# A change to a kernel

A Trainium2 kernel in raw Bass. Each change is traced through the code before it is run; then its result is given, and at the end why.

## The inputs

From the reference program:

~~~python
kernel_name = 'mk_flamingo_gated_d4_seqx_r8_b9ae39'
~~~

The reference program's inputs, by name, type and shape:

~~~text
x: float32 [8, 56, 128]
ctx_1024: float32 [8, 1500, 128]
mask_BxS2_ff1: float32 [8, 1500]
mask_BxS2_bk0: bool [8, 1500]
g_xattn: float32 [4]
g_ffn: float32 [4]
L0_xattn_wq: float32 [128, 128]
L0_xattn_wk: float32 [128, 128]
L0_xattn_wv: float32 [128, 128]
L0_xattn_ln_gamma: float32 [128]
L0_xattn_ln_beta: float32 [128]
L0_xattn_dense_w: float32 [128, 128]
L0_xattn_dense_b: float32 [128]
L0_ffn_w_gate: float32 [512, 128]
L0_ffn_w_up: float32 [512, 128]
L0_ffn_w_down: float32 [128, 512]
L1_xattn_q_w: float32 [128, 128]
L1_xattn_q_b: float32 [128]
L1_xattn_k_w: float32 [128, 128]
L1_xattn_k_b: float32 [128]
L1_xattn_v_w: float32 [128, 128]
L1_xattn_v_b: float32 [128]
L1_xattn_o_w: float32 [128, 128]
L1_xattn_o_b: float32 [128]
L1_ffn_router_w: float32 [16, 128]
L1_ffn_gate_up_w: float32 [16, 128, 256]
L1_ffn_down_w: float32 [16, 128, 128]
L1_ffn_shared_gate_w: float32 [256, 128]
L1_ffn_shared_up_w: float32 [256, 128]
L1_ffn_shared_down_w: float32 [128, 256]
L2_xattn_ln_x_w: float32 [128]
L2_xattn_ln_x_b: float32 [128]
L2_xattn_ln_l_w: float32 [128]
L2_xattn_ln_l_b: float32 [128]
L2_xattn_Wq: float32 [128, 512]
L2_xattn_Wkv: float32 [128, 1024]
L2_xattn_q_scale: float32 [64]
L2_xattn_k_scale: float32 [64]
L2_xattn_Wo: float32 [512, 128]
L2_xattn_ln_o_w: float32 [128]
L2_xattn_ln_o_b: float32 [128]
L2_ffn_w1: float32 [512, 128]
L2_ffn_b1: float32 [512]
L2_ffn_w2: float32 [128, 512]
L2_ffn_b2: float32 [128]
L2_ffn_gamma: float32 [128]
L2_ffn_beta: float32 [128]
L3_xattn_Wv: float32 [128, 128]
L3_xattn_Wk: float32 [128, 128]
L3_xattn_Wq: float32 [128, 128]
L3_xattn_Wo: float32 [128, 128]
L3_xattn_bo: float32 [128]
L3_ffn_gate_w: float32 [8, 128]
L3_ffn_gate_up_w: float32 [8, 1024, 128]
L3_ffn_down_w: float32 [8, 128, 512]
~~~

## The kernel

This version passes the check below. Parts that the changes do not touch are left out, as marked.

~~~python
from contextlib import ExitStack, contextmanager
import numpy as np
import concourse.bass as bass
from concourse import mybir
F32 = mybir.dt.float32
F16 = mybir.dt.float16
BF16 = mybir.dt.bfloat16
U8 = mybir.dt.uint8
ALU = mybir.AluOpType
ACT = mybir.ActivationFunctionType
AX = mybir.AxisListType
D = 128
B = 8
S = 56
N = B * S
NT = 4
TT = N // NT
C = 1500
KT = 12
KP = C // KT
CL = C + S
SP = 64
H16, HD16 = 16, 8
H8, HD8 = 8, 64
I2 = H8 * HD8
FF = 512
E1 = 18
E3 = 8
MAGIC = 12582912.0
NEG = -1e30
CST = {}
# ... lines 32 to 38 stand in the diff
SLOT_HEAD = [4 * g + 2 * r + a for r in range(2) for g in range(4) for a in range(2)]
def constants():
    c = np.zeros((D, CST_N), np.float32)
    def put(name, a):
        a = np.asarray(a, np.float32)
        c[:a.shape[0], CST[name][0]:CST[name][1]] = a.reshape(a.shape[0], -1)
    f = np.arange(D)
    put("ident", np.eye(D))
    put("blk", f[:, None] // HD16 == f[None, :] // HD16)
    keys = np.arange(SP)[None, :]
    causal = np.where((keys > np.arange(SP)[:, None]) | (keys >= S), NEG, 0.0)
    put("causal", np.concatenate([causal, causal]))
    half = HD16 // 2
    freqs = np.float32(1.0) / np.float32(10000.0) ** (np.arange(half, dtype=np.float32) / np.float32(half))
    ang = np.tile(np.arange(S, dtype=np.float32), B)[None, :] * freqs[f % half][:, None]
    cos, sin = np.cos(ang), np.sin(ang)
    put("cosk", cos)
    put("sink", sin)
    put("cosq", cos * np.float32(HD16 ** -0.5))
    put("sinq", sin * np.float32(HD16 ** -0.5))
    rot = np.zeros((D, D))
    for i in f:
        if i % HD16 < half:
            rot[i + half, i] = -1.0
        else:
            rot[i - half, i] = 1.0
    put("rot", rot)
# ... lines 66 to 82 stand in the diff
    put("denB", den_b)
    put("rank", np.tile(16.0 - np.arange(16), (D, 1)))
    put("gmask", f[:, None] // 32 == np.arange(4)[None, :])
    sel = np.zeros((D, 2, 4, D), np.float16)
    for g in range(4):
        for hh in range(4):
            for d in range(HD16):
                src = (4 * g + hh) * 8 + d
# ... lines 91 to 98 stand in the diff
L1_LOADS = 5
# ... lines 100 to 106 stand in the diff
class Chain:
    def __init__(self, eng, sem):
        self.eng, self.sem, self.n, self.turns = eng, sem, 0, None
    def step(self, ins):
        ins.then_inc(self.sem, 1)
        self.n += 1
    def sync(self):
        self.eng.wait_ge(self.sem, self.n if self.turns is None else self.turns + self.n)
    def link(self, ins):
        self.step(ins)
        self.sync()
    @contextmanager
    def loop(self, i, per_turn, turns):
        before = self.n
        self.turns = i * per_turn
        yield
        assert self.n - before == per_turn, self.n - before
        self.turns = None
        self.n = before + per_turn * turns
class Count:
    def __init__(self, eng, sem):
        self.eng, self.sem, self.n = eng, sem, 0
# ... lines 129 to 134 stand in the diff
    ctx = ExitStack()
    with ctx:
        def sb(name, shape, dt=F32):
            return ctx.enter_context(nc.sbuf_tensor(name, shape, dt))[tuple(slice(0, n) for n in shape)]
        def sem(name):
            return ctx.enter_context(nc.semaphore(name))
        d_cln = nc.dram_tensor("d_cln", (B, KP, KT * D), F32).ap()
        d_clnT = nc.dram_tensor("d_clnT", (B, D, 2, C), F16).ap()
        d_k3 = nc.dram_tensor("d_k3", (B, 4, 4, 24, C), F16).ap()
        d_v3 = nc.dram_tensor("d_v3", (B, KP, KT * 192), F32).ap()
        d_att = nc.dram_tensor("d_att", (B, H16, S, HD16), F32).ap()
# ... lines 146 to 148 left out
        ps = ctx.enter_context(nc.psum_tensor("ps", [128, 8, 512], F32))
# ... lines 150 to 182 left out
        def cs(name, rows=D):
            a, b = CST[name]
            return cst[0:rows, a:b]
        ident = cs("ident")
        def spread(name, rows=TT, n=NT):
# ... lines 188 to 190 left out
        at = [0]
        def carve(shape, dt=F32):
            n = int(np.prod(shape[1:]))
            words = n if dt == F32 else (n + 1) // 2
            a = arena[0:shape[0], at[0]:at[0] + words]
            at[0] += words
            assert at[0] <= ARENA, at[0]
            if dt != F32:
                a = a.bitcast(dt)
            if len(shape) == 2:
                return a
            names = "abcd"[:len(shape) - 1]
            return a.rearrange("p (" + " ".join(names) + ") -> p " + " ".join(names),
                               **dict(zip(names[1:], shape[2:])))
# ... lines 205 to 215 left out
        v3 = [carve([KP, KT, 192]) for _ in range(2)]
# ... lines 217 to 220 left out
        at[0] = 0
# ... lines 222 to 244 left out
        at[0] = big2_at
        psum2 = [carve([KP, N]) for _ in range(2)]
        rden = carve([D, N])
        at[0] = core_end
# ... lines 249 to 270 left out
        at[0] = core_end
        clnT_s = [carve([D, 2, CL], F16) for _ in range(2)]
        cln_s = [carve([KP, KT + 1, D]) for _ in range(2)]
# ... lines 274 to 277 left out
        sscl = [carve([KP, N]) for _ in range(2)]
        pexp = [carve([KP, N]) for _ in range(2)]
        rnl = carve([S, B, H8])
        at[0] = max(at[0], l1_end)
# ... lines 282 to 287 left out
        at[0] = core_end
        kst = [carve([D, 4, C], F16) for _ in range(2)]
        v3s = [carve([KP, KT, 192]) for _ in range(2)]
        q3 = carve([D, 4, N], F16)
        q_hi = carve([D, N], F16)
# ... lines 293 to 301 stand in the diff
        at[0] = core_end
        h3 = [carve([D, 4, N]) for _ in range(2)]
        wh3 = [carve([D, 2, 2 * FF], F16) for _ in range(2)]
# ... lines 305 to 309 left out
        a_ready, v3_ones = sem("first_weights_ready"), sem("l3_value_blocks_set")
# ... lines 311 to 353 left out
        l2_kn = sem("l2_latent_key_norms")
        l2_acc, l2_den = sem("l2_probs_added"), sem("l2_denominators")
        l2_done = sem("l2_batch_done")
# ... lines 357 to 364 stand in the diff
        l3_done = sem("l3_attention_done")
        st_out = sem("out_stored")
        lat_ready, l3_free, out_ready = sem("latents_ready"), sem("l2_memory_free"), sem("out_ready")
        block = ctx.enter_context(nc.Block())
        def batch(t, b):
            names = "abcd"[:len(t.shape) - 2]
            return t[bass.ds(b, 1)].rearrange("o p " + " ".join(names) + " -> (o p) " + " ".join(names))
        k3_in = d_k3.rearrange("n g e (s d) c -> n s (g e) d c", s=3)
        @block.sync
        def _(sp):
            def load_context(b, p):
                src = io["ctx"][bass.ds(b, 1)].rearrange("o (p j) d -> (o p) j d", j=KT)
                sp.dma_start(c_in[p][0:112], src[0:112]).then_inc(ld_c[p], 16)
                sp.dma_start(c_in[p][112:KP], src[112:KP]).then_inc(ld_c[p], 16)
            def load_turned(b, p):
                sp.dma_start(cT[p].rearrange("p j n -> p (j n)"), batch(io["ctxT"], b)).then_inc(ld_t[p], 16)
            n_first = 4
            first = [[(ident, io["cst"][:, 0:D]),
                      (vec[:, 0:n_first, :], io["vec"][0:n_first].unsqueeze(0).broadcast_to([D, n_first, D]))],
                     [(w_k3, io["L3_wkT"]), (w_l0[:, 0, :], io["L0_wk"]), (w_l0[:, 1, :], io["L0_wv"])],
                     [(w_v3, io["L3_wvT"]), (em, io["mask"].rearrange("b (p j) -> p b j", j=KT)), (w_k2, io["L2_wk"])]]
            for k, loads in enumerate(first):
                for dst, src in loads:
                    sp.dma_start(dst, src).then_inc(ld_a[k], 16)
# ... lines 389 to 402 left out
            def store_results(b, p, more=True):
# ... lines 404 to 406 left out
                for s, part in enumerate((k_hi[p], k_lo[p], k_hi[p])):
                    sp.dma_start(k3_in[bass.ds(b, 1), s].rearrange("o h d c -> (o h) d c"), part).then_inc(st[p], 16)
                sp.wait_ge(a_free, a_uses(b) + 3 + 9)
                sp.dma_start(batch(d_v3, b), v3[p].rearrange("p j d -> p (j d)")).then_inc(st[p], 16)
# ... lines 411 to 418 left out
            for dst, src in rest:
                sp.dma_start(dst, src).then_inc(ld_w, 16)
# ... lines 421 to 431 left out
            sp.dma_start(w_l1, io["L1_w"]).then_inc(l1_ld, 16)
            sp.dma_start(w_col1, io["L1_cols"]).then_inc(l1_ld, 16)
            sp.dma_start(w_r1, io["L1_router"]).then_inc(l1_ld, 16)
            for dst, name in ((w_kT2, "L2_wkT"), (w_vT2, "L2_wvT"), (w_o2, "L2_wo"), (w_q2, "L2_wq"),
                              (qk_col, "qk_cols")):
                sp.dma_start(dst, io[name]).then_inc(ld_m, 16)
            def load_experts1(g, p):
                sp.dma_start(wex[p][:, 0:G1 * 3 * D], batch(io["L1_ex"], g)).then_inc(ex_ld[p], 16)
# ... lines 440 to 457 left out
            def load_keys2(b, p):
                sp.dma_start(clnT_s[p][:, :, 0:C], batch(d_clnT, b)).then_inc(l2_ld[p], 16)
                sp.dma_start(clnT_s[p][:, :, C:CL], d_latT[:, :, bass.ds(b * S, S)]).then_inc(l2_ld[p], 16)
# ... lines 461 to 463 left out
                sp.dma_start(cln_s[p][0:S, KT, 0:D], d_lat[bass.ds(b * S, S), :]).then_inc(l2_ld[p], 16)
# ... lines 465 to 471 left out
            with sp.Fori(0, B // 2 - 1) as i:
# ... lines 473 to 476 left out
            def load_keys3(b, p, u):
                src = d_k3[bass.ds(b, 1)].rearrange("o g e r c -> (o e) r g c")
                at = 500 * u
                for hh in range(4):
                    sp.dma_start(kst[p][32 * hh + 8:32 * hh + 32, :, at:at + 500], src[hh, :, :, at:at + 500])\
                        .then_inc(l3_ld[p][u], 16)
            def load_values3(b, p):
                src = batch(d_v3, b).rearrange("p (j d) -> p j d", j=KT)
                sp.dma_start(v3s[p][0:112], src[0:112]).then_inc(l3_ldv[p], 16)
                sp.dma_start(v3s[p][112:KP], src[112:KP]).then_inc(l3_ldv[p], 16)
            sp.wait_ge(l3_free, 1)
# ... lines 488 to 494 stand in the diff
                load_values3(b, b)
            with sp.Fori(0, B // 2 - 1) as i:
                for p in range(2):
                    b = 2 * i + p
                    for u in range(3):
                        sp.wait_ge(l3_s0, KT * b + 4 * (u + 1))
                        sp.wait_ge(l3_s, KT * b + 4 * (u + 1))
                        load_keys3(b + 2, p, u)
                    sp.wait_ge(l3_pv, KT * (b + 1) + 2)
                    load_values3(b + 2, p)
            def load_gate_up3(e, p):
                sp.dma_start(wex[p][:, 0:2 * FF], batch(io["L3_ex"], e)[:, 0:2 * FF]).then_inc(ex_ld[p], 16)
            def load_down3(e, p):
                sp.dma_start(wex[p][:, 2 * FF:], batch(io["L3_ex"], e)[:, 2 * FF:]).then_inc(ex_ldd[p], 16)
# ... lines 509 to 511 left out
            with sp.Fori(0, E3 // 2 - 1) as i:
# ... lines 513 to 522 left out
        def _(pe):
# ... lines 524 to 555 left out
            def context(b, p, loads, first=False):
                pe.wait_ge(ld_t[p], 16 * loads)
# ... lines 558 to 639 left out
            pe.matmul(ps[0:D, 0, 0:N], cs("rot"), k1T, start=True, stop=True).then_inc(l1_kv, 1)
            def head_parity(w, r):
                return w.rearrange("p (h r d) -> p r h d", r=2, d=HD16)[:, r]
            for r in range(2):
                for b in range(B):
                    dst = ps[SP * r:SP * r + S, 2, 64 * b:64 * b + 64]
# ... lines 646 to 650 left out
            pe.matmul(ps[0:D, 1, 0:5], cs("mean"), mw, start=True, stop=True).then_inc(wsum, 1)
# ... lines 652 to 691 left out
            pe.matmul(ps[0:D, 2, 0:N], cs("rot"), q1T[:, 0:N], start=True, stop=True).then_inc(product, 1)
            op.next()
            def scores1(i):
# ... lines 695 to 697 left out
                for e in range(2):
                    at = (2 * i + e) * S
# ... lines 700 to 718 left out
            def turn_out1(i):
# ... lines 720 to 722 left out
                pe.transpose(ps[0:D, 7, 0:D], o1, ident).then_inc(l1_ot, 1)
# ... lines 724 to 750 left out
            def gate_up1(s, loads):
                if s % G1 == 0:
                    pe.wait_ge(ex_ld[s // G1 % 2], 16 * loads)
# ... lines 754 to 797 left out
            def sim2(b, p, t):
                rows, cols = (KP, KP * t) if t < KT else (S, C)
                pe.wait_ge(l2_sc, (KT + 1) * b + t + 1)
                if t == KT:
                    pe.nop().then_inc(pe_passed, 1)
# ... lines 803 to 807 left out
            def pv2(b, p, t):
                rows = KP if t < KT else S
# ... lines 810 to 814 left out
            def denominators2(b, p):
                pe.wait_ge(l2_acc, (KT + 1) * (b + 1) + 2)
                pe.matmul(ps[0:D, 5 + 2 * p, 0:N], cs("mean", KP), psum2[p], start=True, stop=True).then_inc(l2_den, 1)
            def batch2(b, p, loads, first=False, more=True):
                for t in range(KT + 1):
                    if t + 2 <= KT:
                        sim2(b, p, t + 2)
                    elif more:
                        if t + 2 == KT + 1:
                            pe.wait_ge(l2_ld[1 - p], 80 * loads)
# ... lines 825 to 833 left out
            with pe.Fori(1, B // 2 - 1) as i:
# ... lines 835 to 837 left out
            batch2(B - 1, 1, None, more=False)
# ... lines 839 to 849 left out
            pe.matmul(ps[0:D, 1, 0:N], w_q3[:, :], xT, start=True, stop=True).then_inc(product, 1)
            op.next()
            for g in range(4):
# ... lines 853 to 870 stand in the diff
                for g in range(4):
                    for r in range(2):
                        rows = slice(64 * r, 64 * r + 64)
                        mm = pe.matmul(ps[0:KP, 2 * (t % 2) + r, 112 * g:112 * g + 112],
                                       kst[p][rows, g, KP * t:KP * t + KP],
                                       qst3[rows, b:b + 1, g, 2 * r:2 * r + 2, :].rearrange("p o h q -> p (o h q)"),
                                       start=True, stop=True)
                        if r == 0 and g == 3:
                            mm.then_inc(l3_s0, 1)
                mm.then_inc(l3_s, 1)
            def pv3(b, p, t):
                pe.wait_ge(l3_p, KT * b + t + 3)
                for g in range(4):
# ... lines 884 to 927 stand in the diff
            op.next()
            transposes(z, 0)
            op.next()
            by_tokens(xT, w_r3[:, :], 1, cols=E3)
            def gate_up3(e, p, c):
                for m in range(2):
                    at = FF * m + D * c
                    for n, (a, w) in enumerate(((0, 0), (1, 0), (0, 1))):
                        mm = pe.matmul(ps[0:D, 2 + 2 * (c % 2) + m, 0:N], wh3[p][:, w, at:at + D], xTh[:, a, :],
                                       start=(n == 0), stop=(n == 2))
                mm.then_inc(ex_gu, 1)
            def down3(e, p, loads):
                pe.wait_ge(ex_ldd[p], 16 * loads)
# ... lines 941 to 961 left out
        def _(act):
            act.nop().then_inc(a_free, 3)
            act.nop().then_inc(l2_p, 2)
            act.nop().then_inc(l3_p, 2)
# ... lines 966 to 976 left out
            def context(b, p, loads, first=False, more=True):
                if first:
                    deviation(0)
                act.wait_ge(st[p], 96 * loads)
                for u in range(3):
                    act.wait_ge(d_full, 9 * b + 3 + u + 1)
                    act.copy(k_hi[p][:, 500 * u:500 * u + 500], ps[0:D, 3 + u, 0:500]).then_inc(k_hi_ready, 1)
                act.wait_ge(l0_kn, b + 1)
                for u in range(6):
# ... lines 986 to 989 left out
                    act.copy(kraw[:, 2 * u:2 * u + 2, :], src[:, :, 0, :]).then_inc(a_free, 1)
                if more:
# ... lines 992 to 994 left out
                if first:
                    act.wait_ge(v3_ones, 4)
                for u in range(3):
                    k = bank_a(b, 6 + u)
                    src = ps[0:KP, k, :].rearrange("p (j n) -> p j n", j=4)
# ... lines 1000 to 1007 stand in the diff
                for u in range(3):
                    act.wait_ge(d_full, 9 * b + 6 + u + 1)
                    act.copy(clnT[p][:, 0, 500 * u:500 * u + 500], ps[0:D, 3 + u, 0:500]).then_inc(cln_hi, 1)
# ... lines 1011 to 1013 left out
            with act.Fori(0, B // 2 - 1) as i:
                context(2 * i + 1, 1, i + 1)
                context(2 * i + 2, 0, i + 2)
            context(B - 1, 1, B // 2, more=False)
# ... lines 1018 to 1024 left out
            act.copy(c56T, ps[0:D, 0, 0:N]).then_inc(l1_ak, 1)
# ... lines 1026 to 1028 left out
            for r in range(2):
                act.wait_ge(l1_kv, 4 + r)
                rows = slice(SP * r, SP * r + S)
# ... lines 1032 to 1040 left out
            def probs1(i):
# ... lines 1042 to 1044 left out
                act.activation(pr1[i % 2], sc1[i % 2], ACT.Exp).then_inc(l1_p, 1)
# ... lines 1046 to 1081 left out
            act.copy(qT2[64:D, 1::2, :], ps[64:D, 0:4, 0:N]).then_inc(from_act, 1)
            act.wait_ge(to_act, 3)
            act.activation(qss[:, 1, :], qss[:, 1, :], ACT.Sqrt).then_inc(from_act, 1)
            for half in range(2):
                act.wait_ge(product, PRODUCT["queries2"] + half)
                for h in range(4 * half, 4 * half + 4):
                    act.copy(qtT[:, 0, h, :], ps[0:D, (4 + h) % 8, 0:N]).then_inc(qt_hi, 1)
            with act.Fori(0, B // 2) as i:
                for p in range(2):
                    b = 2 * i + p
                    for t in range(KT + 1):
                        n = (KT + 1) * b + t
                        rows = KP if t < KT else S
                        act.wait_ge(l2_sc, n + 3)
                        act.wait_ge(l2_pv, n + 1)
                        act.wait_ge(l2_acc, n + 1)
                        bias = kbias[:, bass.ds(b, 1), t] if t < KT else lbias[0:S, :]
                        act.activation(pexp[(t + p) % 2][0:rows], sscl[(t + p) % 2][0:rows], ACT.Exp, bias=bias)\
                            .then_inc(l2_p, 1)
# ... lines 1101 to 1120 stand in the diff
            def split_hi3(e, p, loads):
                act.wait_ge(ex_ld[p], 16 * (E1 // G1 // 2) + 16 * loads)
                if not isinstance(e, int) or e > 1:
                    act.wait_ge(ex_gu, E1 + 4 * (e - 1))
                act.copy(wh3[p][:, 0, :], wex[p][:, 0:2 * FF]).then_inc(ex_hi, 1)
            def gelu3(e, p, loads, more=True):
                for c in range(4):
                    act.wait_ge(ex_gu, E1 + 4 * e + c + 1)
                    act.activation(exs[c % 2], ps[0:D, 2 + 2 * (c % 2), 0:N], ACT.Gelu).then_inc(ex_act, 1)
                    if c == 0 and more:
                        split_hi3(e + 1, 1 - p, loads)
            gelu3(0, 0, 1)
            act.wait_ge(to_act, 8)
            act.activation(sm8[:, 0], sm8[:, 7], ACT.Exp).then_inc(from_act, 1)
            gelu3(1, 1, 2)
            with act.Fori(1, E3 // 2 - 1) as i:
# ... lines 1137 to 1139 left out
            gelu3(E3 - 1, 1, None, more=False)
        @block.gpsimd
        def _(pool):
            for p in range(2):
                pool.nop().then_inc(st[p], 96)
            pool.nop().then_inc(ex_acc, 2)
            ch = Chain(pool, pool_s)
            for p in range(2):
# ... lines 1148 to 1156 stand in the diff
                for p in range(2):
                    b = 2 * i + p
                    pool.wait_ge(l0_kn, b + 2)
                    ch.link(pool.tensor_tensor(kn, kn, spread("L0_g", KP, KT), ALU.mult))
# ... lines 1161 to 1163 left out
                    ch.step(pool.tensor_copy(rhs0[:, :, D:D + 1], em[:, bass.ds(b, 1), :].rearrange("p o j -> p (o j)")
                                             .unsqueeze(2)))
                    ch.step(pool.tensor_copy(rhs0[:, :, D + 1:D + 2], em2[:, bass.ds(b, 1), :]
                                             .rearrange("p o j -> p (o j)").unsqueeze(2)))
                    pool.tensor_tensor(rhs0[:, :, 0:D], c_in[p], sm[:, 11, 0:KT].unsqueeze(2)
                                       .broadcast_to([KP, KT, D]), ALU.mult).then_inc(l0_rhs, 1)
            rs = [0]
            def rsqrt(n=1):
                for _ in range(n):
# ... lines 1173 to 1180 left out
            pool.nop().then_inc(l1_zero, 1)
            rsqrt()
            def key_blocks(i):
                for e in range(2):
                    at = (2 * i + e) * S
                    ins = pool.tensor_tensor(kblk[i % 2][:, e, :, 0:S], k1T[:, at:at + S].unsqueeze(1)
# ... lines 1187 to 1190 left out
                ins.then_inc(l1_kq, 1)
# ... lines 1192 to 1212 left out
            with pool.Fori(0, B // 2) as i:
                for p in range(2):
                    b = 2 * i + p
                    for t in range(KT + 1):
                        n = (KT + 1) * b + t
                        rows = KP if t < KT else S
                        pool.wait_ge(l2_p, n + 3)
                        if t == 0:
                            pool.wait_ge(l2_den, b + 1)
                            ins = pool.tensor_tensor(psum2[p], pexp[(t + p) % 2],
                                                     cs("mean", KP)[:, 0:1].broadcast_to([KP, N]), ALU.mult)
                        else:
                            pool.wait_ge(l2_acc, n + 2)
                            ins = pool.tensor_tensor(psum2[p][0:rows], psum2[p][0:rows], pexp[(t + p) % 2][0:rows],
                                                     ALU.add)
                        ins.then_inc(l2_acc, 1)
            rsqrt()
            rsqrt(2)
            rsqrt()
            pool.wait_ge(l3_free, 2)
            with pool.Fori(0, B) as b:
                pool.tensor_tensor(qst3[:, bass.ds(b, 1)].rearrange("p o g h q -> p (o g) h q"),
                                   q3[:, :, bass.ds(b * S, S)].unsqueeze(2).broadcast_to([D, 4, 4, S]),
                                   gm4.unsqueeze(1).unsqueeze(3).broadcast_to([D, 4, 4, S]), ALU.mult)\
                    .then_inc(l3_q, 1)
            rsqrt()
            ch.link(pool.memset(y2, 0.0))
            with pool.Fori(0, E3 // 2) as i:
                for p in range(2):
                    e = E1 + 2 * i + p
                    pool.wait_ge(ex_acc, e + 2)
                    add_expert(e, p)
        @block.vector
        def _(dve):
# ... lines 1247 to 1249 left out
            def tt(out, a, b, op):
                return dve.tensor_tensor(out, a, b, op)
            def over(col, shape):
                return col.unsqueeze(2).broadcast_to(shape)
            def signal(s, after=None):
# ... lines 1255 to 1257 left out
                dve.nop().then_inc(s, 1)
            def layernorm(src, dst, eps, gain=None, bias=None):
# ... lines 1260 to 1283 left out
            def turned(dst, k):
                product_in.next()
                dve.tensor_copy(dst, ps[0:D, k, 0:N]).then_inc(operand, 1)
            def quantise(src, tmp, dst, scales, ffn=None):
# ... lines 1288 to 1306 left out
                if ffn is None:
                    dve.tensor_scalar(dst, tmp, 127.0, None, ALU.min).then_inc(operand, 1)
                    return
                for t in range(NT + 1):
                    if t < NT:
                        dve.tensor_scalar(dst[:, t, :], tmp[:, t, :], 127.0, None, ALU.min).then_inc(h_rows, 1)
# ... lines 1313 to 1316 left out
            def weight_sums():
                dve.wait_ge(ld_w, N_LOADS * 16)
                dve.tensor_reduce(mw, wraw, AX.X, ALU.add, apply_absolute_value=True).then_inc(wsum_in, 1)
                ch.step(dve.tensor_copy(ident_h, ident))
                ch.step(dve.tensor_copy(gm4, cs("gmask")))
# ... lines 1322 to 1337 left out
            dve.nop().then_inc(d_free, 3)
            dve.nop().then_inc(sq_used, SQ)
            dve.nop().then_inc(acc_used, 2)
            dve.nop().then_inc(l0_kn, 1)
            dve.nop().then_inc(l2_sc, 2)
            dve.nop().then_inc(l2_done, 2)
# ... lines 1344 to 1350 stand in the diff
            dve.nop().then_inc(ex_w, 2)
            dve.nop().then_inc(acc_full, 1)
            dve.wait_ge(ld_a[0], A_LOADS[0] * 16)
            ch.link(dve.tensor_scalar(w_c, ident, 1.0 / D, None, ALU.subtract))
            tt(w_c, w_c, vec[:, V128.index("L2_xw"), :], ALU.mult).then_inc(a_ready, 1)
            def l0_weights():
                dve.wait_ge(ld_a[1], A_LOADS[1] * 16)
                ch.link(dve.tensor_reduce(colv, w_l0, AX.X, ALU.add))
                ch.link(dve.tensor_scalar(colv, colv, 1.0 / D, None, ALU.mult))
                tt(w_l0, w_l0, over(colv, [D, 2, D]), ALU.subtract).then_inc(a_ready, 1)
# ... lines 1361 to 1363 left out
            def l0_take(b, p):
                dve.wait_ge(acc_full, b + 2)
                dve.tensor_copy(kv_all[:, bass.ds(b, 1), :].rearrange("p o n -> p (o n)"),
# ... lines 1367 to 1376 left out
            def statistics(b, p, loads):
                dve.wait_ge(ld_c[p], 32 * loads)
# ... lines 1379 to 1390 left out
            def context(b, p, loads, first=False, more=True):
# ... lines 1392 to 1394 left out
                dve.wait_ge(st[p], 96 * loads)
                for j in range(KT):
                    if j % 4 == 0:
                        dve.wait_ge(d_full, 9 * b + j // 4 + 1)
                    ins = dve.scalar_tensor_tensor(cln[p][:, j, :], ps[0:KP, 3 + j // 4, D * (j % 4):D * (j % 4) + D],
                                                   sm[:, 6, j:j + 1], spread("L2_xb", KP, 1)[:, 0, :],
                                                   ALU.mult, ALU.add)
                    if j % 4 == 3:
                        ins.then_inc(d_free, 1)
# ... lines 1404 to 1427 left out
                tt(kn, kraw, r[:, :, 0:1].broadcast_to([KP, KT, D]), ALU.mult).then_inc(l0_kn, 1)
# ... lines 1429 to 1450 left out
            dve.nop().then_inc(ctx_done, 1)
            dve.nop().then_inc(operand, 1)
# ... lines 1453 to 1480 left out
            tt(at0.rearrange("p b (h e) -> p (b h) e", h=16), ps[0:S, 6:8, :].rearrange("p k (h e) -> p (k h) e", e=8),
               over(rd0.rearrange("p b h -> p (b h)"), [S, D, 8]), ALU.mult).then_inc(l0_att, 1)
# ... lines 1483 to 1527 left out
            def shift1(i):
# ... lines 1529 to 1532 left out
                tt(sc.rearrange("p (k h) s -> p k h s", k=2), ps[:, 0:2, :]
                   .rearrange("p k (h s) -> p k h s", h=8),
                   cs("causal").unsqueeze(1).unsqueeze(1).broadcast_to([D, 2, 8, SP]), ALU.add).then_inc(l1_sr, 1)
                dve.wait_ge(l1_sr, i + 1)
                ch.link(dve.tensor_reduce(m1[:, 0, :], sc, AX.X, ALU.max))
                tt(sc, sc, over(m1[:, 0, :], [D, 16, SP]), ALU.subtract).then_inc(l1_m, 1)
            def normalise1(i):
# ... lines 1540 to 1543 left out
                for e in range(2):
                    rows = slice(64 * e, 64 * e + 64)
                    ch.step(dve.reciprocal(m1[rows, 1, :].rearrange("p (h r) -> p h r", r=2), outs[rows, e, :, :, HD16]))
                ch.sync()
                for e in range(2):
                    rows = slice(64 * e, 64 * e + 64)
                    r1 = m1[rows, 1, :].rearrange("p (h r) -> p h r", r=2)
                    ins = tt(o1[rows].rearrange("p (h r d) -> p h r d", h=8, r=2), outs[rows, e, :, :, 0:HD16],
# ... lines 1552 to 1554 left out
                ins.then_inc(l1_on, 1)
# ... lines 1556 to 1567 left out
            def pick(v, n, k, low):
                rank = cs("rank", TT)[:, 0:n].unsqueeze(1).broadcast_to([TT, NT, n])
# ... lines 1570 to 1587 left out
            def weigh(e, p, weight, first):
                dve.wait_ge(ex_dn, first + e + 1)
                dve.wait_ge(ex_acc, first + e + 1)
                tt(big[:, :, D * p:D * p + D], ps[0:TT, 6 + p, :].rearrange("p (t n) -> p t n", t=NT),
                   weight.broadcast_to([TT, NT, D]), ALU.mult).then_inc(ex_w, 1)
# ... lines 1593 to 1618 left out
            dve.nop().then_inc(lat_ready, 1)
            dve.nop().then_inc(operand, 1)
# ... lines 1621 to 1636 left out
            tt(bigf, ps[0:TT, 0:4, :].rearrange("p t (h d) -> p (t h) d", h=H8),
               over(qss[:, 2, :], [TT, NT * H8, HD8]), ALU.mult).then_inc(operand, 1)
# ... lines 1639 to 1653 left out
            def scale2(b, p, t):
                n = (KT + 1) * b + t
                rows = KP if t < KT else S
# ... lines 1657 to 1660 left out
                tt(sscl[(t + p) % 2][0:rows].rearrange("p (h q) -> p h q", h=H8),
                   ps[0:rows, (t + p) % 2, 0:N].rearrange("p (h q) -> p h q", h=H8),
                   over(norm, [rows, H8, S]), ALU.mult).then_inc(l2_sc, 1)
            def reciprocals2(b, p, c):
                if c == 0:
                    dve.wait_ge(l2_den, b + 3)
                at = TT * c
# ... lines 1668 to 1711 left out
            product_in.next()
            ch.link(dve.tensor_scalar(xT2, ps[0:D, 1, 0:N], float(D) ** -0.5, None, ALU.mult))
            ch.link(dve.tensor_copy(q_hi, xT2))
            tt(q_lo, xT2, q_hi, ALU.subtract).then_inc(operand, 1)
# ... lines 1716 to 1743 stand in the diff
            product_in.next()
            ch.link(tt(y, ps[0:TT, 2, :].rearrange("p (t n) -> p t n", t=NT), spread("L3_bo"), ALU.add))
            residual(3, y)
            dve.nop().then_inc(l3_done, 1)
# ... lines 1748 to 1761 left out
            ch.link(dve.tensor_reduce(acol[:, 5, :], logits, AX.X, ALU.max))
            tt(sm8[:, 7], logits, over(acol[:, 5, :], [TT, NT, E3]), ALU.subtract).then_inc(to_act, 1)
# ... lines 1764 to 1791 left out
            dve.nop().then_inc(out_ready, 1)
def kernel(**inputs):
# ... lines 1794 to 1798 left out
    cst, sel, pad = constants()
# ... lines 1800 to 1804 left out
    io = {
# ... lines 1806 to 1829 left out
        "qk_cols": np.stack([np.tile(a["L2_xattn_q_scale"], 2), np.tile(a["L2_xattn_k_scale"], 2)], axis=1),
# ... lines 1831 to 1847 left out
    io = {name: np.ascontiguousarray(v) for name, v in io.items()}
# ... lines 1849 to 1855 left out
~~~

## The check

Each version is built for the chip and then run in the instruction-level simulator with its race detector on. The run must end, and the outputs must be finite and agree with the reference within bounds. A version can fail by a data race, a semaphore race, a deadlock, NaN or inf, wrong values, a read of memory that it has not written, or a refusal by the build. The simulator fills memory that was never written with NaN and refuses most reads of bytes that still belong to an earlier tile.

## Change 1, to the kernel above

~~~diff
--- before.py
+++ after.py
@@ -32,7 +32,7 @@
 _at = 0
 for _name, _n in (("ident", D), ("blk", D), ("causal", SP), ("cosq", N), ("sinq", N), ("cosk", N), ("sink", N),
                   ("rot", D), ("mean", D), ("hmask", 16), ("numA", 3 * D), ("denA", 3 * D),
-                  ("numB", 2 * D), ("denB", 2 * D), ("rank", 16), ("gmask", 4)):
+                  ("numB", D), ("denB", D), ("rank", 16), ("gmask", 4)):
     CST[_name] = (_at, _at + _n)
     _at += _n
 CST_N = _at
@@ -66,17 +66,15 @@
     put("mean", np.ones((D, D)))
     put("hmask", f[:, None] // HD16 == np.arange(16)[None, :])
     num_a, den_a = np.zeros((D, 3, D)), np.zeros((D, 3, D))
-    num_b, den_b = np.zeros((D, 2, D)), np.zeros((D, 2, D))
+    num_b, den_b = np.zeros((D, D)), np.zeros((D, D))
     for g in range(4):
         for h in range(3):
             for d in range(HD16):
                 num_a[32 * g + 8 * h + d, h, SLOT_HEAD[3 * g + h] * 8 + d] = 1.0
                 den_a[32 * g + 24, h, SLOT_HEAD[3 * g + h] * 8 + d] = 1.0
-    for g in range(2):
-        for h in range(2):
-            for d in range(HD16):
-                num_b[32 * g + 8 * h + d, h, SLOT_HEAD[12 + 2 * g + h] * 8 + d] = 1.0
-                den_b[32 * g + 16, h, SLOT_HEAD[12 + 2 * g + h] * 8 + d] = 1.0
+        for d in range(HD16):
+            num_b[32 * g + d, SLOT_HEAD[12 + g] * 8 + d] = 1.0
+            den_b[32 * g + HD16, SLOT_HEAD[12 + g] * 8 + d] = 1.0
     put("numA", num_a)
     put("denA", den_a)
     put("numB", num_b)
@@ -91,8 +89,8 @@
                 sel[src, 0, g, 32 * hh + 8 + d] = 1.0
                 sel[src, 0, g, 32 * hh + 16 + d] = 1.0
                 sel[src, 1, g, 32 * hh + 24 + d] = 1.0
-    pad = np.zeros((2, 8, C), np.float16)
-    pad[0] = 1.0
+    pad = np.zeros((2, 8, 4, C), np.float16)
+    pad[0, 0:4] = np.eye(4)[:, :, None]
     return c, sel, pad
 A_LOADS = (2, 3, 3)
 N_LOADS = 14
@@ -100,7 +98,11 @@
 SQ = 6
 G1 = 3
 PRODUCT = {"ffn0_in": 10, "latent_q": 19, "latent_k": 23, "latent_qT": 24, "queries2": 25}
-MAX_BANKS = (4, 5, 7)
+MAX_BANKS, TURN = (4, 5, 7), 24
+MAX_ORDER = [(0, u) for u in range(24)]
+for _b in range(1, B):
+    MAX_ORDER += [(_b, 0), (_b, 1), (_b - 1, TURN)] + [(_b, u) for u in range(2, 24)]
+MAX_ORDER.append((B - 1, TURN))
 OPERAND = {"kvt": 2, "latentsT": 17, "x3T": 28}
 V128 = ["L0_g", "L0_b", "L2_xw", "L2_xb", "L0_db", "L1_vb", "L1_ob", "L2_lw", "L2_lb", "L2_ow", "L2_ob",
         "L2f_b2", "L2f_g", "L2f_be", "L3_bo"]
@@ -129,6 +131,8 @@
     def next(self, k=1):
         self.n += k
         self.eng.wait_ge(self.sem, self.n)
+def max_bank_of(b, u):
+    return MAX_BANKS[MAX_ORDER.index((b, u)) % 3]
 def a_uses(b):
     return 0 if isinstance(b, int) and b == 0 else 21 * b - 12
 def build(nc, io, out):
@@ -293,9 +297,8 @@
         q_lo = carve([D, N], F16)
         qst3 = carve([D, B, 4, 4, S], F16)
         p3 = [carve([KP, 16, S]) for _ in range(2)]
-        oA = carve([D, B, 3, S])
-        oB = carve([64, B, 2, S])
-        mx3 = carve([TT, 2, 4, 3])
+        o3 = carve([D, B, 4, S])
+        mx3 = [carve([TT, 2, 4, 3]) for _ in range(2)]
         m3 = carve([TT, 2, 64])
         sm8 = carve([TT, 8, NT, 8])
         wt3 = carve([TT, NT, 8])
@@ -357,8 +360,9 @@
         l3_ld = [[sem(f"l3_keys_loaded{i}_{u}") for u in range(3)] for i in range(2)]
         l3_ldv = [sem(f"l3_values_loaded{i}") for i in range(2)]
         l3_pad = sem("l3_pad_loaded")
-        l3_q, l3_mxd = sem("l3_queries_ready"), sem("l3_max_done")
+        l3_q = sem("l3_queries_ready")
         l3_mx = [sem(f"l3_max_sim{r}") for r in range(2)]
+        l3_mxd = sem("l3_max_done")
         l3_dg, l3_sh, l3_row = sem("l3_maxima_ready"), sem("l3_maxima_turned"), sem("l3_shift_rows_ready")
         l3_s0 = sem("l3_sim_upper_heads")
         l3_s, l3_p, l3_pv, l3_o = sem("l3_sim"), sem("l3_probs"), sem("l3_pv_tile"), sem("l3_out_copied")
@@ -488,7 +492,7 @@
             for p in range(2):
                 for hh in range(4):
                     sp.dma_start(kst[p][32 * hh:32 * hh + 8],
-                                 io["pad"][hh % 2].unsqueeze(1).broadcast_to([8, 4, C])).then_inc(l3_pad, 16)
+                                 io["pad"][hh % 2]).then_inc(l3_pad, 16)
             for b in range(2):
                 for u in range(3):
                     load_keys3(b, b, u)
@@ -853,18 +857,28 @@
                 pe.matmul(ps[0:D, g, 0:N], sel[:, 0, g, :], q_hi, start=True, stop=False)
                 mm = pe.matmul(ps[0:D, g, 0:N], sel[:, 1, g, :], q_lo, start=False, stop=True)
             mm.then_inc(product, 1)
-            def max_sim(bn, pn, u, loads):
+            def max_bank(bn, u):
+                at = MAX_ORDER.index((bn, u))
+                if at >= 3:
+                    b_was, u_was = MAX_ORDER[at - 3]
+                    if u_was == TURN:
+                        pe.wait_ge(l3_row, 2 * (b_was + 1))
+                    else:
+                        pe.wait_ge(l3_mxd, 24 * b_was + u_was + 1)
+                return MAX_BANKS[at % 3]
+            def max_sim(bn, pn, u):
                 third, g, r = u // 8, u % 8 // 2, u % 2
+                if u == 0:
+                    pe.wait_ge(l3_q, bn + 1)
                 if u % 8 == 0:
-                    pe.wait_ge(l3_ld[pn][third], 64 * loads)
-                pe.wait_ge(l3_mxd, 24 * bn + u + 1)
+                    pe.wait_ge(l3_ld[pn][third], 64 * (bn // 2 + 1))
                 q = qst3[64 * r:64 * r + 64, bn:bn + 1, g, 2 * r:2 * r + 2, :]
-                pe.matmul(ps[0:TT, MAX_BANKS[u % 3], 0:500], q.rearrange("p o h q -> p (o h q)"),
+                pe.matmul(ps[0:TT, max_bank(bn, u), 0:500], q.rearrange("p o h q -> p (o h q)"),
                           kst[pn][64 * r:64 * r + 64, g, 500 * third:500 * third + 500],
                           start=True, stop=True).then_inc(l3_mx[r], 1)
             def turn_maxima(bn):
                 pe.wait_ge(l3_dg, bn + 1)
-                pe.transpose(ps[0:D, MAX_BANKS[0], 0:TT], m3.rearrange("p r n -> p (r n)"), ident[0:TT, 0:TT])\
+                pe.transpose(ps[0:D, max_bank(bn, TURN), 0:TT], m3.rearrange("p r n -> p (r n)"), ident[0:TT, 0:TT])\
                     .then_inc(l3_sh, 1)
             def sim3(b, p, t):
                 pe.wait_ge(l3_p, KT * b + t + 1)
@@ -884,44 +898,45 @@
                     pe.matmul(ps[32 * g:32 * g + 32, 6, 0:168], v3s[p][:, t, 32 * g:32 * g + 32],
                               p3[t % 2][:, 3 * g:3 * g + 3, :].rearrange("p h q -> p (h q)"),
                               start=(t == 0), stop=(t == KT - 1), skip_group_check=True)
-                for g in range(2):
-                    mm = pe.matmul(ps[32 * g:32 * g + 32, 6, 168:280], v3s[p][:, t, 128 + 32 * g:160 + 32 * g],
-                                   p3[t % 2][:, 12 + 2 * g:14 + 2 * g, :].rearrange("p h q -> p (h q)"),
-                                   start=False, stop=(t == KT - 1), skip_group_check=True)
+                for g in range(4):
+                    mm = pe.matmul(ps[32 * g:32 * g + 16, 6, 168:224], v3s[p][:, t, 128 + 16 * g:144 + 16 * g],
+                                   p3[t % 2][:, 12 + g, :], start=False, stop=(t == KT - 1), skip_group_check=True)
                 mm.then_inc(l3_pv, 1)
-            UNITS = (3, 2, 3, 2, 2, 3, 2, 3, 2, 2, 0, 0)
-            def batch3(b, p, loads, more=True):
-                pe.wait_ge(l3_row, b + 1)
-                if more:
-                    pe.wait_ge(l3_q, b + 2)
+            def batch3(b, p):
+                pe.wait_ge(l3_row, 2 * (b + 1))
                 sim3(b, p, 0)
-                u = 0
                 for t in range(KT):
                     if t + 1 < KT:
                         sim3(b, p, t + 1)
-                    for _ in range(UNITS[t] if more else 0):
-                        max_sim(b + 1, 1 - p, u, loads + p)
-                        u += 1
+                    if t < 10 and b + 1 < B:
+                        max_sim(b + 1, 1 - p, 2 * t + 4)
+                        max_sim(b + 1, 1 - p, 2 * t + 5)
                     if t == 0:
-                        pe.wait_ge(l3_ldv[p], 32 * loads)
+                        pe.wait_ge(l3_ldv[p], 32 * (b // 2 + 1))
                         pe.wait_ge(l3_o, b + 1)
-                    if more and t == KT - 1:
+                    if t == 11 and b + 1 < B:
                         turn_maxima(b + 1)
+                    if t >= 10 and b + 2 < B:
+                        max_sim(b + 2, p, 2 * t - 20)
+                        max_sim(b + 2, p, 2 * t - 19)
                     pv3(b, p, t)
             pe.wait_ge(l3_pad, 8 * 16)
-            pe.wait_ge(l3_q, 1)
             for u in range(24):
-                max_sim(0, 0, u, 1)
+                max_sim(0, 0, u)
+            for u in range(2):
+                max_sim(1, 1, u)
             turn_maxima(0)
+            for u in range(2, 4):
+                max_sim(1, 1, u)
             for b in range(B):
-                batch3(b, b % 2, b // 2 + 1, more=b < B - 1)
+                batch3(b, b % 2)
             pe.wait_ge(l3_o, B + 1)
             for k, names in enumerate((("numA", "numB"), ("denA", "denB"))):
-                parts = [(cs(names[0])[:, D * h:D * h + D], oA[:, :, h, :]) for h in range(3)]
-                parts += [(cs(names[1], 64)[:, D * h:D * h + D], oB[:, :, h, :]) for h in range(2)]
+                parts = [(cs(names[0])[:, D * h:D * h + D], o3[:, :, h, :]) for h in range(3)]
+                parts += [(cs(names[1]), o3[:, :, 3, :])]
                 for n, (w, o) in enumerate(parts):
                     mm = pe.matmul(ps[0:D, k, 0:N].rearrange("p (b q) -> p b q", b=B), w, o,
-                                   start=(n == 0), stop=(n == 4))
+                                   start=(n == 0), stop=(n == 3))
             mm.then_inc(product, 1)
             op.next()
             by_tokens(xT2, w_o3[:, :], 2)
@@ -1000,8 +1015,8 @@
                     dst = v3[p][:, 4 * u:4 * u + 4, :]
                     act.copy(dst[:, :, 0:128].rearrange("p j (g c) -> p j g c", c=32)[:, :, :, 0:24],
                              src[:, :, 0:96].rearrange("p j (g c) -> p j g c", c=24))
-                    act.copy(dst[:, :, 128:192].rearrange("p j (g c) -> p j g c", c=32)[:, :, :, 0:16],
-                             src[:, :, 96:128].rearrange("p j (g c) -> p j g c", c=16))\
+                    act.copy(dst[:, :, 128:192].rearrange("p j (g c) -> p j g c", c=16)[:, :, :, 0:HD16],
+                             src[:, :, 96:128].rearrange("p j (g c) -> p j g c", c=HD16))\
                         .then_inc(a_free, 1)
                 if not first:
                     l2_squares(b, 9, range(KT // 2))
@@ -1101,20 +1116,24 @@
             for t in range(NT):
                 act.wait_ge(to_act, 4 + t)
                 act.activation(big2[:, t, :], big[:, t, :], ACT.Gelu).then_inc(from_act, 1)
-            with act.Fori(0, B // 2) as i:
-                for p in range(2):
-                    b = 2 * i + p
-                    for t in range(KT):
-                        n = KT * b + t
-                        act.wait_ge(l3_s0, n + 1)
-                        act.wait_ge(l3_s, n + 1)
-                        act.wait_ge(l3_pv, n + 1)
-                        act.activation(p3[t % 2].rearrange("p (k h) q -> p k (h q)", k=2),
-                                       ps[0:KP, 2 * (t % 2):2 * (t % 2) + 2, 0:8 * S], ACT.Exp).then_inc(l3_p, 1)
-                    act.wait_ge(l3_pv, KT * (b + 1) + 2)
-                    at_b = bass.ds(b, 1)
-                    act.copy(oA[:, at_b].rearrange("p o h q -> p (o h q)"), ps[0:D, 6, 0:168])
-                    act.copy(oB[:, at_b].rearrange("p o h q -> p (o h q)"), ps[0:64, 6, 168:280]).then_inc(l3_o, 1)
+            def shift_rows3(b):
+                act.wait_ge(l3_sh, b + 1)
+                act.copy(qst3[64:68, b:b + 1, :, 2:4, :].rearrange("p o g h q -> p (o g) (h q)"),
+                         ps[64:68, max_bank_of(b, TURN), 0:TT].unsqueeze(1).broadcast_to([4, 4, TT]))\
+                    .then_inc(l3_row, 1)
+            shift_rows3(0)
+            for b in range(B):
+                for t in range(KT):
+                    n = KT * b + t
+                    act.wait_ge(l3_s0, n + 1)
+                    act.wait_ge(l3_s, n + 1)
+                    act.wait_ge(l3_pv, n + 1)
+                    act.activation(p3[t % 2].rearrange("p (k h) q -> p k (h q)", k=2),
+                                   ps[0:KP, 2 * (t % 2):2 * (t % 2) + 2, 0:8 * S], ACT.Exp).then_inc(l3_p, 1)
+                if b + 1 < B:
+                    shift_rows3(b + 1)
+                act.wait_ge(l3_pv, KT * (b + 1) + 2)
+                act.copy(o3[:, b].rearrange("p h q -> p (h q)"), ps[0:D, 6, 0:224]).then_inc(l3_o, 1)
             act.wait_ge(l3_done, 1)
             act.wait_ge(ex_ld[0], 16 * (E1 // G1 // 2) + 16)
             act.copy(wh3[0][:, 0, :], wex[0][:, 0:2 * FF]).then_inc(ex_hi, 1)
@@ -1148,9 +1167,9 @@
                 ch.step(pool.memset(v3[p], 0.0))
             ch.sync()
             for p in range(2):
-                blocks = v3[p].rearrange("p j (g c) -> p j g c", c=32)
-                pool.memset(blocks[:, :, 0:4, 24:25], 1.0).then_inc(v3_ones, 1)
-                pool.memset(blocks[:, :, 4:6, 16:17], 1.0).then_inc(v3_ones, 1)
+                pool.memset(v3[p].rearrange("p j (g c) -> p j g c", c=32)[:, :, 0:4, 24:25], 1.0).then_inc(v3_ones, 1)
+                pool.memset(v3[p].rearrange("p j (g c) -> p j g c", c=16)[:, :, 8:12, HD16:HD16 + 1], 1.0)\
+                    .then_inc(v3_ones, 1)
             for k in (0, 2):
                 pool.wait_ge(ld_a[k], A_LOADS[k] * 16)
             with pool.Fori(0, B // 2) as i, ch.loop(i, 2 * 3, B // 2):
@@ -1344,7 +1363,6 @@
             dve.nop().then_inc(l2_acc, 2)
             dve.nop().then_inc(l2_den, 2)
             dve.nop().then_inc(l2_pv, 2)
-            dve.nop().then_inc(l3_mxd, 3)
             dve.nop().then_inc(l3_pv, 2)
             dve.nop().then_inc(l3_o, 1)
             dve.nop().then_inc(ex_h, 1)
@@ -1716,28 +1734,27 @@
             product_in.next()
             ch.step(dve.tensor_copy(q3, ps[0:D, 0:4, 0:N]))
             signal(l3_free)
+            def maximum(bn, u):
+                dve.wait_ge(l3_mx[u % 2], 12 * bn + u // 2 + 1)
+                dve.tensor_reduce(mx3[bn % 2][:, u % 2, u % 8 // 2, u // 8:u // 8 + 1],
+                                  ps[0:TT, max_bank_of(bn, u), 0:500], AX.X, ALU.max).then_inc(l3_mxd, 1)
             def maxima(bn):
-                for u in range(24):
-                    dve.wait_ge(l3_mx[u % 2], 12 * bn + u // 2 + 1)
-                    dve.tensor_reduce(mx3[:, u % 2, u % 8 // 2, u // 8:u // 8 + 1], ps[0:TT, MAX_BANKS[u % 3], 0:500], AX.X, ALU.max)\
-                        .then_inc(l3_mxd, 1)
-                dve.wait_ge(l3_mxd, 24 * bn + 27)
-                dve.tensor_reduce(m3[:, :, 0:4], mx3, AX.X, ALU.max, negate=True).then_inc(l3_dg, 1)
+                for u in range(4 if bn else 0, 24):
+                    maximum(bn, u)
+                dve.wait_ge(l3_mxd, 24 * (bn + 1))
+                dve.tensor_reduce(m3[:, :, 0:4], mx3[bn % 2], AX.X, ALU.max, negate=True).then_inc(l3_dg, 1)
+                for u in range(2 if bn + 1 < B else 0):
+                    maximum(bn + 1, u)
                 dve.wait_ge(l3_sh, bn + 1)
-                for r in range(2):
-                    rows = slice(64 * r, 64 * r + 4)
-                    ins = tt(qst3[rows, bass.ds(bn, 1), :, 2 * r:2 * r + 2, :].rearrange("p o g h q -> p (o g) (h q)"),
-                             ps[rows, MAX_BANKS[0], 0:TT].unsqueeze(1).broadcast_to([4, 4, TT]),
-                             over(ident[rows, rows], [4, 4, TT]), ALU.mult)
-                    if r == 0:
-                        ch.step(ins)
-                ins.then_inc(l3_row, 1)
+                dve.tensor_copy(qst3[0:4, bn:bn + 1, :, 0:2, :].rearrange("p o g h q -> p (o g) (h q)"),
+                                ps[0:4, max_bank_of(bn, TURN), 0:TT].unsqueeze(1).broadcast_to([4, 4, TT]))\
+                    .then_inc(l3_row, 1)
+                for u in range(2, 4 if bn + 1 < B else 0):
+                    maximum(bn + 1, u)
             ch.link(dve.memset(m3, 0.0))
-            maxima(0)
-            with dve.Fori(0, B // 2 - 1) as i, ch.loop(i, 2 * 1, B // 2 - 1):
-                for p in range(2):
-                    maxima(2 * i + p + 1)
-            maxima(B - 1)
+            ch.link(dve.memset(ps[0:D, 6, 168:224], 0.0))
+            for b in range(B):
+                maxima(b)
             product_in.next()
             ch.link(dve.reciprocal(xT3, ps[0:D, 1, 0:N]))
             tt(xT2, ps[0:D, 0, 0:N], xT3, ALU.mult).then_inc(operand, 1)
~~~

### Trace

1. Hunks in order.
- CST: `numB`/`denB` shrink from 2*D to D columns. `num_b`/`den_b` now put one head in each of four 32-row groups. `pad` becomes (2, 8, 4, C) with an identity over rows 0:4.
- `MAX_ORDER`, `TURN` and `max_bank_of` assign PSUM banks 4, 5, 7.
- `o3` replaces `oA`/`oB`, and `mx3` is doubled.
- SP: pad loads without a broadcast.
- PE: `max_bank`, `max_sim`, `turn_maxima`, `pv3`, `batch3`, prologue, final products.
- ACT: value copy in 16-column blocks, `shift_rows3`, unrolled loop, one `o3` copy.
- Pool: ones columns of v3.
- DVE: the `l3_mxd` seed is removed, `maxima` is unrolled, and bank 6 is memset.

2. Value layout. ACT writes `dst[:, :, 128:192]` in blocks of 16, columns 0:8, from source columns 96:128 in blocks of 8, so slot 12+k sits at 128+16k. Pool's `[:, :, 8:12, HD16:HD16 + 1]` is columns 136, 152, 168, 184, a 1 after each head. Pool still gives four `v3_ones` increments (two per p), so `act.wait_ge(v3_ones, 4)` holds. Columns 137:144 stay zero from the memset. `pv3` takes `128 + 16 * g:144 + 16 * g` with `p3[.., 12 + g, :]`: rows 0..7 are the head and row 8 its denominator. `num_b` at 32g+d and `den_b` at 32g+8 agree.

3. Are all PSUM rows read by `ps[0:D, 6, 0:224]` written? Part A writes 32 rows of each quadrant, columns 0:168. Part B writes only 16 rows, columns 168:224, so rows 32g+16..32g+31 have no matmul data. `ch.link(dve.memset(ps[0:D, 6, 168:224], 0.0))` fills them. The Trainium skill (PSUM page) says `first_mm` clears bits over bank × quadrant, not data, and that inactive rows of a written quadrant keep their data. They therefore stay 0 through all batches, and num_b/den_b have zero weight there.

4. Part B uses `start=False` at t=0. Group g of part A ran first with start=True on quadrant g, clearing the bits of columns 168:224, so B overwrites at t=0 and adds from t=1. Quadrants 2 and 3, new for B, are cleared by A's g=2 and g=3. Output starts are 0, 32, 64, 96, legal column tiles.

5. Is the memset ordered against PE? DVE runs it, linked, after `product_in.next()`, so after PE's last query product. The first `pv3` follows `pe.wait_ge(l3_row, 2)`, to which DVE contributes after the memset. Max sims use banks 4, 5, 7 only. Of the earlier ACT readers of bank 6, `act.copy(qtT[:, 0, h, :], ps[0:D, (4 + h) % 8, 0:N])` at h = 2 is printed; its ordering, and any others, lie in left-out lines.

6. Does PE issue order match `MAX_ORDER`? The prologue issues (0,0..23), (1,0), (1,1), turn 0, (1,2), (1,3). In batch 0, t=0..9 issue (1,4)..(1,23); t=10 issues (2,0), (2,1); t=11 issues turn 1, then (2,2), (2,3). The list reads (1,23), (2,0), (2,1), (1,TURN), (2,2). These agree. Batch 6 issues (7,4..23), then turn 7 with no batch 8; batch 7 issues none. The list ends with (7,TURN).

7. Bank reuse. (0,TURN) has index 26, bank 7, and waits for (0,23) with `l3_mxd` 24. (1,2), index 27, bank 4, waits for (1,0): 25. (1,4), index 29, bank 7, waits for the turn: `l3_row` 2. DVE increments `l3_mxd` in the order (b,u), so 24b+u+1 is exact without a seed. The first three uses have no wait; the old seed of 3 let them pass too, and they stand behind `l3_q` 1, hence `l3_free` 2, which guards the earlier phase as far as the printed lines show.

8. `l3_row` now has two producers. Can ACT's second increment satisfy the wait for 2 while DVE's first is missing? `shift_rows3(1)` needs `l3_sh` 2, from turn 1, issued inside batch 0 after `pe.wait_ge(l3_row, 2)`. Neither engine can give a third increment before PE has seen both, and the same argument holds at 2(b+1).

9. ACT reads partitions 64:68 and DVE 0:4 of the same TURN bank, possibly at once. The PSUM page says two engines collide per bank × 32-partition quadrant, while different quadrants of one bank run clean. Quadrants 2 and 0 differ.

10. Shift arithmetic. Pad row e of block g is 1 only when e = g, at rows 0:4 and 64:68 (hh even). `qst3` row e gets the transposed row e for every g. The score gains the sum over e of δ(e,g) times row e, which is minus the maximum for g and its half r. Rows r=1 land in h 2:4, as `sim3` reads. Rows 4:8 have zero pad. Before the shift those `qst3` rows are zero from `sel`, so max sims are unshifted.

11. Ordering of the shift writes. Pool wrote `qst3` for b, PE waited `l3_q` at u=0, and the turn follows all max sims of b; ACT and DVE wait `l3_sh`, and `sim3(b,0)` follows `l3_row` 2(b+1). m3 is rewritten only after DVE passed `l3_sh` for the previous turn. `mx3[bn % 2]` keeps early units of bn+1 apart from the reduce of bn.

12. Early key use. `max_sim(2,0,0)` at batch 0, t=10 needs `l3_ld[0][0]` 128. SP loads that third after sim tile 3 (`l3_s` 4), well before, and the later `l3_pv` 14 wait does not stand before it. At batch 1, SP must pass `l3_pv` 14, meaning batch 0 is finished; it is. Third 0 holds u 0..7, so u 0..3 touch no third still used by tiles 4..11.

13. Cycles. At t=11 PE waits `l3_dg` b+2. DVE needs only units already issued, gives dg, then takes (b+2,0), (b+2,1) and waits `l3_sh`. PE's (b+2,2) needs `l3_mxd` of (b+2,0), which DVE does before that wait. ACT after exp(b,11) waits `l3_sh` b+2; PE gives it before `pv3(b,11)`, whose `l3_p` is already met. Batch 7: no shift, then `l3_pv` 98 and the copy. No cycle appears.

14. Space and shapes. `o3` takes 1792 words against 1344+896, and `mx3` 48 against 24, so the arena use falls by 424 words. Later carves move down to about word 19,000 past `core_end`; the printed h3 and wh3 overlay reaches only about 5,600, with lines 305 to 309 left out. The pad DMA is [8,4,C] on both sides. The ACT copy and DVE copy from PSUM with a zero step on the read are legal reads writing SBUF. The removed `ch.loop` goes with its only `ch.step`, so the chain count stays exact.

15. Weighing. No fault is found. The riskiest new access is the copy of 128 rows of bank 6 where 64 rows by 56 columns have no matmul write; the linked memset before `maxima` closes it. Next is the double producer of `l3_row`, closed by the wait at the head of `batch3`. The forecast is a pass.

Verdict before the run: it passes the check (chance of passing: 84 in 100).

### Result

The version passed the check. It also gave the right result on a Trainium2 chip.

## Why change 1 passed

A near version was refused by the build:

~~~text
ValueError: I-6825 (InstTensorCopy): ins[0], tensor 'ps', is in PSUM, which the Pool engine (nc.gpsimd) cannot read or write, and the compiler refuses it. Issue this instruction on nc.vector or nc.scalar, or give it a tensor in SBUF
  line 1867, in kernel: build(nc, aps, out)
  line 1152, in build: @block.gpsimd
  line 1251, in _: pool.tensor_copy(qst3[64:68, b:b + 1, :, 2:4, :].rearrange("p o g h q -> p (o g) (h q)"),
~~~

From that version to this one:

~~~diff
--- before.py
+++ after.py
@@ -901,5 +901,5 @@
                 for g in range(4):
                     mm = pe.matmul(ps[32 * g:32 * g + 16, 6, 168:224], v3s[p][:, t, 128 + 16 * g:144 + 16 * g],
-                                   p3[t % 2][:, 12 + g, :], start=(t == 0), stop=(t == KT - 1), skip_group_check=True)
+                                   p3[t % 2][:, 12 + g, :], start=False, stop=(t == KT - 1), skip_group_check=True)
                 mm.then_inc(l3_pv, 1)
             def batch3(b, p):
@@ -1117,4 +1117,10 @@
                 act.wait_ge(to_act, 4 + t)
                 act.activation(big2[:, t, :], big[:, t, :], ACT.Gelu).then_inc(from_act, 1)
+            def shift_rows3(b):
+                act.wait_ge(l3_sh, b + 1)
+                act.copy(qst3[64:68, b:b + 1, :, 2:4, :].rearrange("p o g h q -> p (o g) (h q)"),
+                         ps[64:68, max_bank_of(b, TURN), 0:TT].unsqueeze(1).broadcast_to([4, 4, TT]))\
+                    .then_inc(l3_row, 1)
+            shift_rows3(0)
             for b in range(B):
                 for t in range(KT):
@@ -1125,4 +1131,6 @@
                     act.activation(p3[t % 2].rearrange("p (k h) q -> p k (h q)", k=2),
                                    ps[0:KP, 2 * (t % 2):2 * (t % 2) + 2, 0:8 * S], ACT.Exp).then_inc(l3_p, 1)
+                if b + 1 < B:
+                    shift_rows3(b + 1)
                 act.wait_ge(l3_pv, KT * (b + 1) + 2)
                 act.copy(o3[:, b].rearrange("p h q -> p (h q)"), ps[0:D, 6, 0:224]).then_inc(l3_o, 1)
@@ -1247,9 +1255,4 @@
                                    gm4.unsqueeze(1).unsqueeze(3).broadcast_to([D, 4, 4, S]), ALU.mult)\
                     .then_inc(l3_q, 1)
-            for b in range(B):
-                pool.wait_ge(l3_sh, b + 1)
-                pool.tensor_copy(qst3[64:68, b:b + 1, :, 2:4, :].rearrange("p o g h q -> p (o g) (h q)"),
-                                 ps[64:68, max_bank_of(b, TURN), 0:TT].unsqueeze(1).broadcast_to([4, 4, TT]))\
-                    .then_inc(l3_row, 1)
             rsqrt()
             ch.link(pool.memset(y2, 0.0))
~~~

The easiest place to break was the shift-row copy. `turn_maxima` leaves the maxima in PSUM, and rows 64 to 67 of that bank must reach `qst3[64:68, ...]` in SBUF. The line that keeps it right is `act.copy(qst3[64:68, b:b + 1, :, 2:4, :]...` in `shift_rows3`: ScalarE can read PSUM. The near version issued the same copy as `pool.tensor_copy(...)`. The message names that line, I-6825 and `ins[0]`, tensor 'ps', and refuses it because Pool cannot read or write PSUM. The Trainium skill's PSUM page states the same rule. The diff also changes part B of `pv3` from `start=(t == 0)` to `start=False`, which the message does not report: part B's start at t=0 would clear the bits that part A had just set in the same bank and quadrant, so part A at t=1 would overwrite its first tile instead of adding to it.

Moving the copy to ACT needs an order that cannot lock. `shift_rows3(0)` stands before the first exponential and needs only turn 0, which PE issues in its prologue. `shift_rows3(b + 1)` stands after the last exponential of batch b and before the `o3` copy. PE issues turn b+1 at t=11 before the last `pv3`, so ACT's wait on `l3_sh` ends. ACT on 64:68 and DVE on 0:4 read different quadrants of one bank, which the PSUM page allows. `pe.wait_ge(l3_row, 2 * (b + 1))` counts both writers.

The trace in hindsight. The forecast was right. Steps 4, 8, 9, 13 and 14 decide it: part B's `start=False`, two `l3_row` producers, quadrants 2 and 0, no cycle through ACT's new wait, and a ScalarE copy that may read PSUM. Recounted: (0,TURN) is index 26, bank 7; (1,2) waits for `l3_mxd` 25; the last `l3_pv` wait is 98; the arena falls by 424 words. Step 15 ranked the copy of bank 6 first, whereas the near version broke on the engine of the shift copy, which step 14 closed in one clause. Steps 5, 7 and 14 rested partly on left-out lines; the pass settles those doubts for the simulator, and the chip gave the right result.

To carry over. When a copy out of PSUM is moved to another engine to share work, check first that this engine can reach PSUM (Pool cannot), then that its new wait stands after every increment its producer needs from it.
